# A change to a kernel

A Trainium2 kernel in raw Bass. Each change is traced through the code before it is run; then its result is given, and at the end why.

## The inputs

From the reference program:

~~~python
kernel_name = 'mk_gnn_preln_d1_gnn_r8_3d1fe4'
_drawn_inputs = setup_inputs
def setup_inputs(seed: int=0):
    np.random.seed(seed)
    _w = jnp.asarray
    def _rec_inputs():
        import jax
        import jax.numpy as jnp
        _gk = jax.random.key(seed)
        x = -0.0002117 + 1 * jax.random.normal(jax.random.fold_in(_gk, 1), (12500, 256), jnp.float32)
        src = jax.random.randint(jax.random.fold_in(_gk, 2), (200000,), 0, 12500, jnp.int32)
        dst = jax.random.randint(jax.random.fold_in(_gk, 3), (200000,), 0, 12500, jnp.int32)
        _o = jnp.argsort(dst, stable=True)
        src = src[_o]
        dst = dst[_o]
        return (x, src, dst)
    x, src, dst = _rec_inputs()
    def _L0_gnn_setup():
        import jax, jax.numpy as jnp
        import numpy as np
        N = 12500
        D = 256
        E = 37500
        BN_EPS = 1e-05
        def _batchnorm(x, gamma, beta):
            mean = jnp.mean(x, axis=0)
            var = jnp.var(x, axis=0)
            return (x - mean) * jax.lax.rsqrt(var + BN_EPS) * gamma + beta
        key = jax.random.key(seed)
        ks = jax.random.split(key, 8)
        h = jax.random.normal(ks[0], (N, D), dtype=jnp.float32)
        edge_index = jax.random.randint(ks[1], (2, E), 0, N, dtype=jnp.int64)
        W1 = jax.random.normal(ks[2], (D, 2 * D), dtype=jnp.float32) / np.sqrt(D)
        b1 = jnp.zeros((2 * D,), dtype=jnp.float32)
        g1 = jnp.ones((2 * D,), dtype=jnp.float32)
        bt1 = jnp.zeros((2 * D,), dtype=jnp.float32)
        W2 = jax.random.normal(ks[3], (2 * D, D), dtype=jnp.float32) / np.sqrt(2 * D)
        b2 = jnp.zeros((D,), dtype=jnp.float32)
        g2 = jnp.ones((D,), dtype=jnp.float32)
        bt2 = jnp.zeros((D,), dtype=jnp.float32)
        eps_gin = jnp.zeros((), dtype=jnp.float32)
        return {'h': h, 'edge_index': edge_index, 'W1': W1, 'b1': b1, 'g1': g1, 'bt1': bt1, 'W2': W2, 'b2': b2, 'g2': g2, 'bt2': bt2, 'eps_gin': eps_gin}
    _L0_gnn_all = _L0_gnn_setup()
    _L0_gnn_in = {k: v for k, v in _L0_gnn_all.items() if k in ('W1', 'b1', 'g1', 'bt1', 'W2', 'b2', 'g2', 'bt2', 'eps_gin')}
    del _L0_gnn_all
    return {'x': x, 'src': src, 'dst': dst, 'L0_gnn_W1': _L0_gnn_in['W1'], 'L0_gnn_b1': _L0_gnn_in['b1'], 'L0_gnn_g1': _L0_gnn_in['g1'], 'L0_gnn_bt1': _L0_gnn_in['bt1'], 'L0_gnn_W2': _L0_gnn_in['W2'], 'L0_gnn_b2': _L0_gnn_in['b2'], 'L0_gnn_g2': _L0_gnn_in['g2'], 'L0_gnn_bt2': _L0_gnn_in['bt2'], 'L0_gnn_eps_gin': _L0_gnn_in['eps_gin']}
def setup_inputs(seed=0):
    import zlib
    import numpy as np
    out = dict(_drawn_inputs(seed))
    spreads = {'L0_gnn_b1': (0.0, 0.8),
     'L0_gnn_g1': (1.0, 0.2),
     'L0_gnn_bt1': (0.0, 0.302),
     'L0_gnn_b2': (0.0, 0.8),
     'L0_gnn_g2': (1.0, 0.2),
     'L0_gnn_bt2': (0.0, 0.1)}
    factors = {}
    for name, (base, spread) in spreads.items():
        noise = np.random.default_rng([zlib.crc32(name.encode()), seed]).standard_normal(out[name].shape)
        drawn = base * np.exp(spread * noise) if base else spread * noise
        out[name] = jnp.asarray(drawn.astype(out[name].dtype))
    for name, factor in factors.items():
        out[name] = (out[name] * factor).astype(out[name].dtype)
    return out
~~~

## The kernel

This version passes the check below. Parts that the changes do not touch are left out, as marked.

~~~python
import concourse.bass as bass
from concourse import mybir
from contextlib import ExitStack
P = 128
# ... lines 5 to 15 stand in the diff
BANK = 512
Q = 4
# ... lines 18 to 24 stand in the diff
def build(nc, x, src, dst, W1, b1, g1, bt1, W2, b2, g2, bt2, eps_gin, out):
    f32, i32 = mybir.dt.float32, mybir.dt.int32
    ALU = mybir.AluOpType
    ACT = mybir.ActivationFunctionType
    X = mybir.AxisListType.X
# ... lines 30 to 41 stand in the diff
    REDGE = E % P
# ... lines 43 to 52 stand in the diff
            return ctx.enter_context(nc.sbuf_tensor(name, shape, dt))
        def sem(name):
            return ctx.enter_context(nc.semaphore(name))
        t_dram = nc.dram_tensor("t_T", (NQ, P, FB, QN), f32, kind="Internal").ap()
# ... lines 57 to 64 stand in the diff
        assert TIN_AT >= sum(MAIN[:2])
# ... lines 66 to 90 stand in the diff
        early_ = piece[0]
        first_i = early_[0:SLOTS, 0:P].bitcast(i32)
        first_f = early_[0:SLOTS, P:2 * P]
        row0 = early_[:, 2 * P:3 * P]
        base_f = early_[:, 384:384 + NG]
        sched = early_[:, 384 + NG:384 + 2 * NG].bitcast(i32)
# ... lines 97 to 102 left out
        eps1 = sb("eps1", [P, 1])
        chk = sb("chk", [P, 4])
        flag_f = sb("flag_f", [1, 1])
        flag = sb("flag", [1, 1], i32)
# ... lines 107 to 122 stand in the diff
        x_tail = aggT[:, :, 0:QN]
        rl = [W2s.rearrange("p f d -> p (f d)").rearrange("p (f n) -> p f n", n=QN),
              sb("rl_odd", [P, DB, QN])]
        mv1 = sb("mv1", [P, FB, 2])
        sc1 = sb("sc1", [P, FB])
# ... lines 128 to 133 left out
        ps = ctx.enter_context(nc.psum_tensor("ps", [P, 8, BANK], f32))
        win_ps = [ps[0:W, b, 0:D] for b in (0, 1)]
        winT_ps = ps[:, 2, 0:DB * W].rearrange("p (f w) -> p f w", w=W)
        hT_ps, hT_last = (ps[:, b, 0:D].rearrange("p (f n) -> p f n", n=P) for b in (3, 0))
        t_ps = [ps[:, 4 + m, :] for m in range(FB)]
        tr_ps = [[ps[:, 2 + b, :] for b in (0, 1)], [ps[:, 4 + b, :] for b in (0, 1)]]
        misc_ps = ps[:, 6, :]
# ... lines 141 to 145 left out
        s_ident, s_iota, s_pad, s_zero, s_w = (sem(n) for n in ("s_ident", "s_iota", "s_pad", "s_zero", "s_w"))
        s_apart = sem("s_apart")
        s_first, s_firstf, s_firstT = sem("s_first"), sem("s_firstf"), sem("s_firstT")
        s_tab = [sem("s_tab_src"), sem("s_tab_dst")]
        s_prm, s_par = sem("s_prm"), sem("s_par")
        s_tabf, s_tr, s_trc = ([sem(f"{a}_{b}") for b in ("src", "dst")] for a in ("s_tabf", "s_tr", "s_trc"))
        s_base, s_pre, s_flagT, s_flag = sem("s_base"), sem("s_pre"), sem("s_flagT"), sem("s_flag")
# ... lines 153 to 159 stand in the diff
        s_xt, s_xbn, s_xmv, s_xsd, s_xrs, s_xst, s_hx, s_hT, s_hTc, s_zt, s_t, s_tb, s_tst, s_td = (
            sem(n) for n in ("s_xt", "s_xbn", "s_xmv", "s_xsd", "s_xrs", "s_xst", "s_hx", "s_hT", "s_hTc", "s_zt",
                             "s_t", "s_tb", "s_tst", "s_td"))
        s_bn1, s_bn2, s_root1, s_root2 = sem("s_bn1"), sem("s_bn2"), sem("s_root1"), sem("s_root2")
        s_tin = [sem(f"s_tin{b}") for b in range(2)]
        s_u, s_c, s_y, s_yst = sem("s_u"), sem("s_c"), sem("s_y"), sem("s_yst")
        s_x = [sem(f"s_x{b}") for b in range(XU)]
        s_o = sem("s_o")
        s_rl, s_oT, s_sum = sem("s_rl"), sem("s_oT"), sem("s_sum")
        NTR = ceil(EB, 4)
        ZP, ZW = NZ // 24, NZ // 32
        ZV = ZP + 12 * ZW
        ZA = [ZV, ZV + NZ // 4, ZV + NZ * 5 // 12, NZ]
# ... lines 173 to 180 stand in the diff
        def over(eng, first, n, body):
            for i in range(min(first, n)):
# ... lines 183 to 186 left out
        def chunks(eng, un, n_full, body, tail):
            rounds = n_full // un
            def round_(r):
                for k in range(un):
                    body(r * un + k, k, r)
            if rounds:
                over(eng, 1, rounds, round_)
            for q in range(rounds * un, n_full):
                body(q, q % un, q // un)
            if TAILN:
                tail(n_full, n_full % un, n_full // un)
# ... lines 198 to 203 left out
        def _(sp):
# ... lines 205 to 220 left out
            for a in (b1, g1, bt1, b2, g2, bt2):
                k = a.shape[0] // P
                sp.dma_start(prm[r:r + k, :], a.rearrange("(r c) -> r c", c=P)).then_inc(s_prm, 16)
                r += k
            sp.dma_start(eps1[:, :], eps_gin.partition_broadcast(P)).then_inc(s_prm, 16)
# ... lines 226 to 234 stand in the diff
                    sp.dma_start(t_dram[q, :, :, :], tb[:, :, :]).then_inc(s_td, 16)
                else:
                    sp.dma_start(t_dram[q, :, :, 0:TAILN], tb_last[:, :, :]).then_inc(s_td, 16)
            def load_x(q, rows_=P):
                k, r = q % XU, q // XU
                if r:
                    sp.wait_ge(s_x[k], 16 * r)
# ... lines 242 to 266 stand in the diff
            sp.wait_ge(s_bn1, 5)
            def load_both(q, k, r):
# ... lines 269 to 275 stand in the diff
            at_u, at_tin = U_AT // XW, TIN_AT // XW
            for m, s, v in ((at_tin + 2, s_u, FB * (last[1] + 1)),
                            (at_tin, s_u, FB * (last[0] + 1)),
                            (at_u + 2, s_c, last[1] + 1),
                            (at_u, s_c, last[0] + 1)):
                for q in range(m, min(m + 2, NQF)):
                    sp.wait_ge(s, v)
                    load_x(q)
            if TAILN:
                sp.wait_ge(s_rl, DB)
                load_x(NQF, TAILN // 4)
        @block.gpsimd
        def _(pool):
            nc.gpsimd.memset(tab_i[0][:, EB - 1, :], 0).then_inc(s_pad, 1)
            nc.gpsimd.memset(tab_i[1][:, EB - 1, :], N).then_inc(s_pad, 1)
            nc.gpsimd.memset(ident[:, :], 0.0).then_inc(s_ident, 1)
# ... lines 292 to 318 stand in the diff
                nc.gpsimd.iota(g_iota, pattern=[[1, GW]], base=0, channel_multiplier=0,
                               allow_small_or_imprecise_dtypes=True).then_inc(s_iota, 1)
                with pool.Fori(0, TILES) as t:
                    wait_apart(pool, s_gi, t + 1)
# ... lines 323 to 331 stand in the diff
                                    x_place(q, rows_)).then_inc(s_o, 16)
            chunks(pool, XU, NQF, store_out, lambda q, k, r: store_out(q, k, r, TAILN // 4))
            pool.wait_ge(s_o, 16 * NQ)
        @block.vector
        def _(dve):
            V = nc.vector
            def partial_moments(rows_of, stats, s_stats):
                for r, o in zip(rows_of, stats):
                    last = V.bn_stats(o, r)
                last.then_inc(s_stats, 1)
            def moments(stats, mean_var, s_stats, s_mean, v):
                wait_apart(dve, s_stats, v)
                for o, m in zip(stats, mean_var):
                    last = V.bn_aggr(m, o)
                last.then_inc(s_mean, 1)
            def scale_and_shift(mean, std, shift, s_root, s_inv, s_done, v):
                dve.wait_ge(s_root, v)
                V.reciprocal(std, std).then_inc(s_inv, 1)
                dve.wait_ge(s_inv, v)
                V.scalar_tensor_tensor(shift, mean, -1.0, std, ALU.mult, ALU.mult).then_inc(s_done, 1)
            done = [0]
            def own(instruction):
                done[0] += 1
                instruction.then_inc(s_par, 1)
                dve.wait_ge(s_par, done[0])
            def zero_more(at, n):
                return V.tensor_copy(aggT[:, :, ZP + at * ZW:ZP + (at + n) * ZW], aggT[:, :, ZP:ZP + n * ZW])
            own(V.memset(row0, 0.0))
            own(V.memset(row0[0:1, :], 1.0))
            own(V.memset(aggT[:, :, ZP:ZP + ZW], 0.0))
            own(zero_more(1, 1))
# ... lines 363 to 369 stand in the diff
            dve.wait_ge(s_tab[1], TAB_LOADS)
            V.tensor_copy(tab_f[1], tab_i[1]).then_inc(s_tabf[1], 1)
            zero_more(10, 2).then_inc(s_zero, 1)
            for b in range(NTR):
# ... lines 374 to 440 stand in the diff
            dve.wait_ge(s_pre, 2)
            with dve.If(ok < 1):
                dve.wait_ge(s_iota, 3)
                V.memset(g_nb, 0.0).then_inc(s_gd, 1)
                with dve.Fori(0, TILES) as t:
                    own = t * (4 + 2 * NW) + 1
# ... lines 447 to 470 left out
                dve.wait_ge(s_gd, TILES * (4 + 2 * NW) + 1)
            def add_window(w):
                at = dve.value_load(base_i[0:1, w:w + 1], min_val=0, max_val=NT * P)
                dve.wait_ge(s_wT, w + 1)
                if w >= 1:
# ... lines 476 to 538 stand in the diff
            def batch_norm(stats_, mean_var, gT, btT, scale, shift, tmp, blocks, s_own, s_root, s_stats, v):
                dve.wait_ge(s_stats, v)
                for f in range(blocks):
                    last = V.bn_aggr(mean_var[:, f, :], stats_[:, f, :])
                last.then_inc(s_own, 1)
                dve.wait_ge(s_root, 1)
# ... lines 545 to 571 left out
        def _(act):
            S = nc.scalar
            act.preload_act_table(ACT.Sqrt)
            def zero_step(n):
                S.memzero(aggT[:, :, ZA[n]:ZA[n + 1]]).then_inc(s_zero, 1)
            zero_step(0)
            act.wait_ge(s_tab[0], TAB_LOADS)
            S.copy(tab_f[0], tab_i[0]).then_inc(s_tabf[0], 1)
            zero_step(1)
            for b in range(NTR):
# ... lines 582 to 614 stand in the diff
            def t_and_b1(q, m):
                act.wait_ge(s_t, FB * q + m + 1)
                if 1 <= q < NQF:
                    if m == 0:
                        act.wait_ge(s_td, 16 * q)
                    act.wait_ge(s_tst, FB * (q - 1) + m + 1)
# ... lines 621 to 631 stand in the diff
                with act.Fori(0, TILES) as t:
                    act.wait_ge(s_gv, t + 1)
                    S.activation(g_mv[:, 1:2], g_mv[:, 1:2], ACT.Sqrt, bias=LN_EPS).then_inc(s_gq, 1)
# ... lines 635 to 671 stand in the diff
                t_and_b1(NQF, m)
            def batch_root(mean_var, tmp, s_own, s_root):
                act.wait_ge(s_own, 1)
                S.activation(tmp[:, :], mean_var[:, :, 1], ACT.Sqrt, bias=BN_EPS).then_inc(s_root, 1)
            batch_root(mv1, tmp1, s_bn1, s_root1)
            act.wait_ge(s_bn1, 5)
            def relu1(q, k, r, n=QN):
# ... lines 679 to 681 left out
                for f in range(FB):
                    S.activation(u[:, k % 2, f, 0:n], tin[:, k % 2, f, 0:n], ACT.Relu, bias=sh1[:, f:f + 1],
                                 scale=sc1[:, f:f + 1]).then_inc(s_u, 1)
# ... lines 685 to 695 left out
        def _(pe):
# ... lines 697 to 700 left out
            def table(n, banks):
                pe.wait_ge(s_tabf[n], 1)
                for b in banks:
                    if b >= 2:
                        pe.wait_ge(s_trc[n], b - 1)
                    for m in range(min(4, EB - 4 * b)):
                        last = T.transpose(tr_ps[n][b % 2][:, m * P:(m + 1) * P], tab_f[n][:, 4 * b + m, :],
                                           ident[:, :])
                    last.then_inc(s_tr[n], 1)
            table(1, range(NTR))
# ... lines 711 to 728 stand in the diff
                if w >= 1:
                    pe.wait_ge(s_add, w)
# ... lines 731 to 737 stand in the diff
                hT = hT_ps if c < NT - 1 else hT_last
                for f in range(DB):
                    last = T.transpose(hT[:, f, 0:n], hx[0:n, f * P:(f + 1) * P], ident[0:n, 0:n])
                last.then_inc(s_hT, 1)
            def times_W1(q, m):
                if m == 0:
# ... lines 744 to 756 stand in the diff
            T.transpose(flag_ps, chk[:, 3:4], ident[:, :]).then_inc(s_flagT, 1)
            pe.wait_ge(s_flag, 1)
            ok = pe.value_load(flag[0:1, 0:1], min_val=0, max_val=1)
            with pe.If(ok < 1):
                with pe.Fori(0, TILES) as t:
                    wait_apart(pe, s_gh, t + 1)
                    with pe.Fori(0, NW) as w:
                        pe.wait_ge(s_gm, t * NW + w + 1)
                        for f in range(DB):
# ... lines 766 to 798 stand in the diff
                times_W1(NQF, m)
            def keep_warm(n, bank):
                for _ in range(n):
                    T.matmul(ps[:, bank, 0:P], ident[:, :], ident[:, :], start=True, stop=True)
            keep_warm(26, 1)
            def times_W2(q, k, r, n=QN):
                if at_least(q, 2):
                    pe.wait_ge(s_y, q - 1)
                for m in range(DB):
                    for f in range(FB):
                        if m == 0:
                            pe.wait_ge(s_u, FB * q + f + 1)
                        last = T.matmul(c_ps[k % 2][m][:, 0:n], W2s[:, f, m * P:(m + 1) * P], u[:, k % 2, f, 0:n],
# ... lines 812 to 844 left out
~~~

## The check

Each version is built for the chip and then run in the instruction-level simulator with its race detector on. The run must end, and the outputs must be finite and agree with the reference within bounds. A version can fail by a data race, a semaphore race, a deadlock, NaN or inf, wrong values, a read of memory that it has not written, or a refusal by the build. The simulator fills memory that was never written with NaN and refuses most reads of bytes that still belong to an earlier tile. The race detector takes semaphore waits and drains, with what follows from them, as order. Queue order serves between TensorE's matmuls and transposes, except in the row-tile case below; on another engine it does not order a compute instruction's write after an earlier compute instruction's read, whatever the distance. It also counts as data races, when nothing orders them, two engines on one PSUM bank and 32-partition quadrant, reads included; two matmuls from different row tiles of one tiling mode into one bank and quadrant; and two Pool instructions in which different Q7 cores both read or both write the same 16 partitions, the cores being counted from each operand's start partition. A wait on an engine's compute instruction covers its earlier compute instructions. Most reads of SBUF or PSUM bytes last written under another tensor's name are refused, padding included.

## Change 1, to the kernel above

~~~diff
--- before.py
+++ after.py
@@ -5,11 +5,10 @@
 D = 256
 F = 512
 DB, FB = D // P, F // P
-GT = 4
-GI = 4
+GT = 8
 PG = 2
-WT = GT * GI // PG
-SLOTS = GT * GI
+SLOTS = GT * PG
+RG = 4
 W = 96
 HALF = (W - 1) / 2
 LN_EPS = BN_EPS = 1e-5
@@ -18,7 +17,7 @@
 QN = Q * P
 XU = 8
 XW = Q * D
-X_FIRST = 7
+X_FIRST = 4
 X_EARLY = 16
 def ceil(a, b):
     return -(-a // b)
@@ -30,12 +29,11 @@
     N, E = x.shape[0], src.shape[0]
     NI = ceil(E, P * SLOTS)
     NT = ceil(N, P)
-    assert NI == NT and NI >= 4 and N % 4 == 0 and NI * GI <= BANK
+    assert NI == NT and NI >= 4 and N % 4 == 0 and NI * PG <= BANK
     LASTN = N - P * (NT - 1)
     NG, NE = NI * PG, NI * SLOTS
     TILES = ceil(E, P)
-    HALVES = ceil(TILES, GT)
-    assert ceil(TILES, WT) == NG and SLOTS - (NE - TILES) > WT
+    assert ceil(TILES, GT) == NG
     EB = ceil(NE, P)
     FULLB = E // (P * P)
     RROWS = E // P - FULLB * P
@@ -43,10 +41,9 @@
     NZ = NT * P + W
     GW = max(w for w in range(1, BANK + 1) if N % w == 0)
     NW = N // GW
-    LAG = 2
     NQF, NQ = N // QN, ceil(N, QN)
     TAILN = N - NQF * QN
-    assert LAG == 2 and NT % Q == 2 and TAILN == P + LASTN
+    assert NT % Q == 2 and TAILN == P + LASTN
     ctx = ExitStack()
     with ctx:
         def sb(name, shape, dt=f32):
@@ -57,8 +54,9 @@
         aggT = sb("aggT", [P, DB, NZ])
         n_early, n_w1, n_sel = max(FB * NQ * 6, 384 + 2 * NG + P), DB * F, 2 * GT * W
         n_tb, n_zt = FB * QN, DB * QN
-        ONCE = [n_early, n_w1, n_sel, n_tb, n_zt, D, D, 2 * D]
-        MAIN = [X_FIRST * XW, sum(ONCE), 2 * EB * P + NE, (SLOTS + 2 * GT) * D]
+        WORK = 7 * XW
+        ONCE = [n_early, n_w1, n_sel, n_tb, n_zt, D]
+        MAIN = [WORK, sum(ONCE), 2 * EB * P + NE, 3 * GT * D]
         U_AT = X_EARLY * XW
         TIN_AT = U_AT + 2 * FB * QN
         ST2_AT = TIN_AT + 2 * FB * QN
@@ -66,25 +64,29 @@
         assert NQF * XW <= ST2_AT
         arena = sb("arena", [P, max(sum(MAIN), ST2_AT + DB * NQ * 6)])
         work, once, tables, ring = (arena[:, sum(MAIN[:n]):sum(MAIN[:n + 1])] for n in range(4))
-        assert MAIN[0] >= 4 * EB * P and (DB + FB) * TAILN <= EB * P
+        assert WORK >= max(4 * EB * P, 3 * GT * D + 4 * D) and FB * TAILN <= EB * P and n_zt <= EB * P
         u = arena[:, U_AT:TIN_AT].rearrange("p (b f n) -> p b f n", b=2, n=QN)
         tin = arena[:, TIN_AT:ST2_AT].rearrange("p (b f n) -> p b f n", b=2, n=QN)
         st2 = arena[:, ST2_AT:ST2_AT + DB * NQ * 6].rearrange("p (f s) -> p f s", f=DB)
-        rows = ring[:, 0:SLOTS * D].rearrange("p (s d) -> p s d", d=D)
-        hrow = ring[:, SLOTS * D:].rearrange("p (b s d) -> p b s d", b=2, d=D)
+        rows = [a.rearrange("p (k d) -> p k d", d=D) for a in
+                (ring[:, 0:GT * D], ring[:, GT * D:2 * GT * D], work[:, 0:GT * D], work[:, GT * D:2 * GT * D])]
+        hrow = [a.rearrange("p (k d) -> p k d", d=D) for a in
+                (ring[:, 2 * GT * D:3 * GT * D], work[:, 2 * GT * D:3 * GT * D])]
+        after_hrow = [work[:, 3 * GT * D + n * D:3 * GT * D + (n + 1) * D] for n in range(4)]
         tab_i = [work[:, n * EB * P:(n + 1) * EB * P].bitcast(i32).rearrange("p (b e) -> p b e", e=P) for n in (0, 1)]
         tab_f = [work[:, (2 + n) * EB * P:(3 + n) * EB * P].rearrange("p (b e) -> p b e", e=P) for n in (0, 1)]
         piece = [once[:, sum(ONCE[:n]):sum(ONCE[:n + 1])] for n in range(len(ONCE))]
-        g_row, g_h = work[:, 0:D], work[:, D:2 * D]
-        g_sel = work[:, 2 * D:2 * D + GW]
-        g_iota = work[:, 1024:1024 + GW]
-        g_dst = work[:, 1600:1601]
-        g_stat, g_mv, g_nb = work[:, 1610:1616], work[:, 1620:1622], work[:, 1624:1625]
-        g_idx = work[:, 1632:1633].bitcast(i32)
+        spare = piece[3]
+        g_row, g_h = spare[:, 0:D], spare[:, D:2 * D]
+        g_sel = spare[:, 2 * D:2 * D + GW]
+        g_iota = spare[:, 1024:1024 + GW]
+        g_dst = spare[:, 1600:1601]
+        g_stat, g_mv, g_nb = spare[:, 1610:1616], spare[:, 1620:1622], spare[:, 1624:1625]
+        g_idx = spare[:, 1632:1633].bitcast(i32)
         src_i = tables[:, 0:EB * P].bitcast(i32)
         dst_f = tables[:, EB * P:2 * EB * P]
         rel = tables[:, 2 * EB * P:2 * EB * P + NE]
-        rel_g = rel.rearrange("p (g k) -> p g k", k=WT)
+        rel_g = rel.rearrange("p (g k) -> p g k", k=GT)
         idx = sb("idx", [P, SLOTS], i32)
         base_i = sb("base_i", [1, NG], i32)
         sel = piece[2].rearrange("p (b k w) -> p b k w", b=2, w=W)
@@ -107,16 +109,15 @@
         st = sb("st", [P, 2, GT, 6])
         mv = sb("mv", [P, 2, GT, 2])
         nb = sb("nb", [P, 2, GT])
-        xt = piece[5]
+        xt = (piece[5], after_hrow[2])
         xst = sb("xst", [P, 6])
         xmv = sb("xmv", [P, 2])
         xnb = sb("xnb", [P, 1])
-        hx = piece[6]
-        zt = piece[4].rearrange("p (f n) -> p f n", n=QN)
+        hx = after_hrow[3]
+        zt = [a.rearrange("p (f n) -> p f n", n=QN) for a in (piece[4], tables[:, EB * P:EB * P + n_zt])]
         tb = piece[3].rearrange("p (f n) -> p f n", n=QN)
-        zt_last = tables[:, 0:DB * TAILN].rearrange("p (f n) -> p f n", n=TAILN)
-        tb_last = tables[:, DB * TAILN:(DB + FB) * TAILN].rearrange("p (f n) -> p f n", n=TAILN)
-        win_sb = [piece[7][0:W, b * D:(b + 1) * D] for b in (0, 1)]
+        tb_last = tables[:, 0:FB * TAILN].rearrange("p (f n) -> p f n", n=TAILN)
+        win_sb = [a[0:W, :] for a in after_hrow[0:2]]
         W1s = piece[1].rearrange("p (k n) -> p k n", n=F)
         W2s = sb("W2s", [P, FB, D])
         st1 = piece[0][:, 0:FB * NQ * 6].rearrange("p (f s) -> p f s", f=FB)
@@ -153,7 +154,7 @@
         s_gd, s_gi, s_gr, s_gs, s_gh, s_gm, s_gp, s_gv, s_gq, s_gend = (
             sem(n) for n in ("s_gd", "s_gi", "s_gr", "s_gs", "s_gh", "s_gm", "s_gp", "s_gv", "s_gq", "s_gend"))
         s_idx = sem("s_idx")
-        s_rows = [sem(f"s_rows{j}") for j in range(GI)]
+        s_rows = [sem(f"s_rows{r}") for r in range(RG)]
         s_bn, s_mv, s_sd, s_rstd, s_st, s_h, s_sel, s_agg, s_add = (
             sem(n) for n in ("s_bn", "s_mv", "s_sd", "s_rstd", "s_st", "s_h", "s_sel", "s_agg", "s_add"))
         s_ev, s_wT = sem("s_ev"), sem("s_wT")
@@ -173,8 +174,8 @@
         def wait_apart(eng, s, value):
             eng.wait_ge(s, value)
             eng.sem_inc(s_apart, 1)
-        def tiles_of(i, j):
-            return GT if not isinstance(i, int) or i < NI - 1 else max(0, min(GT, TILES - (i * GI + j) * GT))
+        def tiles_of(g):
+            return min(GT, TILES - g * GT)
         TAB_LOADS = 16 * (bool(FULLB) + bool(RROWS) + bool(REDGE))
         def at_least(i, least):
             return not isinstance(i, int) or i >= least
@@ -226,9 +227,11 @@
             sp.dma_start(W1s[:, :, :], W1.rearrange("(k p) n -> p k n", p=P)).then_inc(s_w, 16)
             sp.dma_start(W2s[:, :, :], W2.rearrange("(k p) n -> p k n", p=P)).then_inc(s_w, 16)
             def load_node_tile(c, n=P):
-                if at_least(c, 1):
-                    sp.wait_ge(s_hx, c)
-                sp.dma_start(xt[0:n, :], x[bass.ds(c * P, n), :]).then_inc(s_xt, 16)
+                if c == 1:
+                    sp.wait_ge(s_add, 1)
+                if c >= 2:
+                    sp.wait_ge(s_hx, c - 1)
+                sp.dma_start(xt[c % 2][0:n, :], x[bass.ds(c * P, n), :]).then_inc(s_xt, 16)
             def store_t(q):
                 sp.wait_ge(s_tb, FB * (q + 1))
                 if q < NQF:
@@ -242,25 +245,23 @@
                 sp.dma_start(x_place(q, rows_),
                              x[q * QN:q * QN + rows_ * 4, :].rearrange("(p b k) d -> p b (k d)", b=2, k=2)
                              ).then_inc(s_x[k], 16)
-            load_node_tile(0)
-            for c in range(1, NT - 1):
-                load_node_tile(c)
-                if c >= Q + LAG and c % Q == LAG:
-                    store_t((c - Q - LAG) // Q)
-            load_node_tile(NT - 1, LASTN)
-            for q in range(min(X_FIRST, NQF)):
-                load_x(q)
+            for c in range(NT):
+                load_node_tile(c, P if c < NT - 1 else LASTN)
+                if c > 2 * Q and c % Q == 1:
+                    store_t((c - 2 * Q - 1) // Q)
             def load_t(q, k, r, n=QN):
                 if at_least(q, 2):
                     sp.wait_ge(s_u, FB * (q - 1))
                 sp.dma_start(tin[:, k % 2, :, 0:n],
                              t_dram[bass.ds(q, 1), :, :, 0:n].rearrange("c p f n -> p (c f) n")
                              ).then_inc(s_tin[k % 2], 16)
-            sp.wait_ge(s_agg, HALVES)
+            sp.wait_ge(s_add, NG)
             sp.wait_ge(s_td, 16 * (NQF - 1))
             ahead = min(2, NQF - 1)
             for q in range(ahead):
                 load_t(q, q, 0)
+            for q in range(X_FIRST):
+                load_x(q)
             store_t(NQF - 1)
             store_t(NQF)
             sp.wait_ge(s_td, 16 * NQ)
@@ -269,7 +270,7 @@
                 if at_least(q, ahead):
                     load_t(q, k, r)
                 if isinstance(q, int):
-                    for m in range(X_FIRST + 2 * q, min(X_FIRST + 2 * q + 2, X_EARLY, NQF)):
+                    for m in range(X_FIRST + q, min(X_FIRST + q + 1, X_EARLY, NQF)):
                         load_x(m)
             chunks(sp, 8, NQF, load_both, lambda q, k, r: load_t(q, k, r, TAILN))
             last = [NQ - 1 - (NQ - 1 - b) % 2 for b in (0, 1)]
@@ -292,27 +293,27 @@
             pool.wait_ge(s_ident, 1)
             nc.gpsimd.affine_select(out=ident[:, :], in_=ident[:, :], compare_op=ALU.not_equal, fill=1.0, base=0,
                                     pattern=[[-1, P]], channel_multiplier=1).then_inc(s_ident, 1)
-            nc.gpsimd.iota(sched, pattern=[[P, NI], [0, PG]], base=P * (1 - LAG),
+            nc.gpsimd.iota(sched, pattern=[[P, NI], [0, PG]], base=-P,
                            channel_multiplier=0).then_inc(s_iota, 1)
             nc.gpsimd.iota(iota_w[:, :], pattern=[[1, W]], base=0, channel_multiplier=0,
                            allow_small_or_imprecise_dtypes=True).then_inc(s_iota, 1)
             nc.gpsimd.memset(aggT[:, :, 0:ZP], 0.0).then_inc(s_zero, 1)
-            def gather(i):
-                for j in range(GI):
-                    g = i * GI + j
-                    tiles = tiles_of(i, j)
-                    if not tiles:
-                        continue
-                    if at_least(i, 1):
-                        pool.wait_ge(s_h, g - GI + 1)
-                    wait_apart(pool, s_idx, g + 1)
-                    for k in range(tiles):
-                        s = j * GT + k
-                        nc.gpsimd.indirect_dma_start(
-                            out=rows[:, s, :], out_offset=None, in_=x[:, :],
-                            in_offset=bass.IndirectOffsetOnAxis(ap=idx[:, s:s + 1], axis=0)).then_inc(s_rows[j], 16)
-            gather(0)
-            gather(1)
+            def gather(g):
+                if g == 0:
+                    wait_apart(pool, s_idx, 1)
+                if g == PG:
+                    pool.wait_ge(s_trc[1], NTR)
+                    wait_apart(pool, s_trc[0], NTR)
+                if g >= RG:
+                    wait_apart(pool, s_h, g - RG + 1)
+                for k in range(tiles_of(g)):
+                    t = g * GT + k
+                    at = idx[:, t:t + 1] if g < PG else src_i[:, t:t + 1]
+                    nc.gpsimd.indirect_dma_start(
+                        out=rows[g % RG][:, k, :], out_offset=None, in_=x[:, :],
+                        in_offset=bass.IndirectOffsetOnAxis(ap=at, axis=0)).then_inc(s_rows[g % RG], 16)
+            for g in range(RG):
+                gather(g)
             pool.wait_ge(s_flag, 1)
             ok = pool.value_load(flag[0:1, 0:1], min_val=0, max_val=1)
             with pool.If(ok < 1):
@@ -323,9 +324,8 @@
                     nc.gpsimd.indirect_dma_start(
                         out=g_row, out_offset=None, in_=x[:, :],
                         in_offset=bass.IndirectOffsetOnAxis(ap=g_idx, axis=0)).then_inc(s_gr, 16)
-            for i in range(2, NI - 1):
-                gather(i)
-            gather(NI - 1)
+            for g in range(RG, NG):
+                gather(g)
             def store_out(q, k, r, rows_=P):
                 pool.wait_ge(s_sum, q + 1)
                 nc.gpsimd.dma_start(out[bass.ds(q * QN, rows_ * 4), :].rearrange("(p b k) d -> p b (k d)", b=2, k=2),
@@ -363,7 +363,7 @@
             dve.wait_ge(s_first, 16)
             V.tensor_copy(first_f, first_i).then_inc(s_firstf, 1)
             dve.wait_ge(s_firstT, 1)
-            V.tensor_copy(idx[:, :], misc_ps[:, 0:SLOTS]).then_inc(s_idx, GI)
+            V.tensor_copy(idx[:, :], misc_ps[:, 0:SLOTS]).then_inc(s_idx, 1)
             own(zero_more(2, 2))
             own(zero_more(4, 4))
             zero_more(8, 2).then_inc(s_zero, 1)
@@ -374,67 +374,55 @@
                 w = min(4, EB - 4 * b) * P
                 dve.wait_ge(s_tr[1], b + 1)
                 V.tensor_copy(dst_f[:, 4 * b * P:4 * b * P + w], tr_ps[1][b % 2][:, 0:w]).then_inc(s_trc[1], 1)
-            def statistics(i, j):
-                dve.wait_ge(s_rows[j], 64 * i + 16 * tiles_of(i, j))
-                partial_moments([rows[:, j * GT + k, :] for k in range(GT)], [st[:, j % 2, k, :] for k in range(GT)],
+            def statistics(g):
+                n, v = tiles_of(g), g // RG * GT + tiles_of(g)
+                dve.wait_ge(s_rows[g % RG], 16 * v)
+                partial_moments([rows[g % RG][:, k, :] for k in range(n)], [st[:, g % 2, k, :] for k in range(n)],
                                 s_bn)
-            def mean_and_var(i, j):
-                g, r = i * GI + j, j % 2
-                if at_least(g, 2):
+            def mean_and_var(g):
+                if g >= 2:
                     dve.wait_ge(s_h, g - 1)
-                moments([st[:, r, k, :] for k in range(GT)], [mv[:, r, k, :] for k in range(GT)], s_bn, s_mv, g + 1)
-            def scale(i, j):
-                r = j % 2
-                scale_and_shift(mv[:, r, :, 0], mv[:, r, :, 1], nb[:, r, :], s_sd, s_rstd, s_st, i * GI + j + 1)
-            def selection(i, j):
-                g = i * GI + j
+                n = tiles_of(g)
+                moments([st[:, g % 2, k, :] for k in range(n)], [mv[:, g % 2, k, :] for k in range(n)], s_bn, s_mv,
+                        g + 1)
+            def one_over(std, s_root, s_inv, v):
+                dve.wait_ge(s_root, v)
+                V.reciprocal(std, std).then_inc(s_inv, 1)
+            def shift_of(mean, std, shift, s_inv, s_done, v):
+                dve.wait_ge(s_inv, v)
+                V.scalar_tensor_tensor(shift, mean, -1.0, std, ALU.mult, ALU.mult).then_inc(s_done, 1)
+            def inverse(g):
+                one_over(mv[:, g % 2, :, 1], s_sd, s_rstd, g + 1)
+            def shift(g):
+                shift_of(mv[:, g % 2, :, 0], mv[:, g % 2, :, 1], nb[:, g % 2, :], s_rstd, s_st, g + 1)
+            def selection(g):
                 if g >= 2:
                     dve.wait_ge(s_agg, g - 1)
-                V.tensor_tensor(sel[:, j % 2, :, :],
-                                rel[:, bass.ds(g * GT, GT)].unsqueeze(2).to_broadcast([P, GT, W]),
+                V.tensor_tensor(sel[:, g % 2, :, :],
+                                rel[:, g * GT:(g + 1) * GT].unsqueeze(2).to_broadcast([P, GT, W]),
                                 iota_w[:, :].unsqueeze(1).to_broadcast([P, GT, W]), ALU.is_equal).then_inc(s_sel, 1)
-            def next_rows(i, j):
-                V.tensor_copy(idx[:, j * GT:(j + 1) * GT],
-                              src_i[:, bass.ds((i + 1) * SLOTS + j * GT, GT)]).then_inc(s_idx, 1)
-            statistics(0, 0)
-            mean_and_var(0, 0)
+            statistics(0)
+            mean_and_var(0)
             dve.wait_ge(s_base, 1)
             own(V.tensor_scalar(base_f, misc_ps[:, 0:NG], HALF, None, ALU.add))
             dve.wait_ge(s_iota, 2)
-            own(V.tensor_tensor(rel_g, dst_f[:, 0:NE].rearrange("p (g k) -> p g k", k=WT),
-                                base_f.unsqueeze(2).to_broadcast([P, NG, WT]), ALU.subtract))
-            scale(0, 0)
-            dve.wait_ge(s_trc[0], NTR)
-            next_rows(0, 0)
+            own(V.tensor_tensor(rel_g, dst_f[:, 0:NE].rearrange("p (g k) -> p g k", k=GT),
+                                base_f.unsqueeze(2).to_broadcast([P, NG, GT]), ALU.subtract))
             own(V.tensor_scalar(iota_w[:, :], iota_w[:, :], -HALF, None, ALU.add))
-            selection(0, 0)
-            statistics(0, 1)
-            mean_and_var(0, 1)
+            selection(0)
             own(V.tensor_tensor(base_f, base_f, sched, ALU.subtract))
-            scale(0, 1)
-            next_rows(0, 1)
-            selection(0, 1)
-            statistics(0, 2)
-            mean_and_var(0, 2)
             own(V.tensor_reduce(chk[:, 0:1], rel, X, ALU.max, apply_absolute_value=True))
             own(V.tensor_reduce(chk[:, 1:2], base_f, X, ALU.min))
             own(V.tensor_scalar(chk[:, 2:3], chk[:, 0:1], -1.0, 2 * HALF, ALU.mult, ALU.add))
             V.tensor_reduce(chk[:, 3:4], chk[:, 1:3], X, ALU.min).then_inc(s_pre, 1)
-            scale(0, 2)
-            next_rows(0, 2)
-            selection(0, 2)
-            statistics(0, 3)
-            mean_and_var(0, 3)
+            statistics(1)
             dve.wait_ge(s_flagT, 2)
             own(V.tensor_reduce(flag_f[:, :], flag_ps, X, ALU.min))
             V.tensor_scalar(flag[:, :], flag_f[:, :], HALF, None, ALU.is_ge).then_inc(s_flag, 1)
             V.tensor_copy(prmT[:, :], prm_ps).then_inc(s_par, 1)
             V.tensor_scalar(eps1[:, :], eps1[:, :], 1.0, None, ALU.add).then_inc(s_par, 1)
             dve.wait_ge(s_par, done[0] + 2)
-            scale(0, 3)
-            next_rows(0, 3)
             V.tensor_copy(base_i[:, :], misc_ps[0:1, 0:NG]).then_inc(s_pre, 1)
-            selection(0, 3)
             dve.wait_ge(s_flag, 1)
             ok = dve.value_load(flag[0:1, 0:1], min_val=0, max_val=1)
             dve.wait_ge(s_zero, 6)
@@ -476,63 +464,68 @@
                     dve.wait_ge(s_add, w)
                 z = aggT[:, :, bass.ds(at, W)]
                 V.tensor_tensor(z, z, winT_ps, ALU.add).then_inc(s_add, 1)
-            def statistics_node_tile(c, n=P):
+            def rows_of_node_tile(c):
+                return P if c < NT - 1 else LASTN
+            def statistics_node_tile(c):
+                n = rows_of_node_tile(c)
                 dve.wait_ge(s_xt, 16 * c + 16)
-                partial_moments([xt[0:n, :]], [xst[0:n, :]], s_xbn)
-            def mean_and_var_node_tile(c, n=P):
+                partial_moments([xt[c % 2][0:n, :]], [xst[0:n, :]], s_xbn)
+            def mean_and_var_node_tile(c):
+                n = rows_of_node_tile(c)
+                if c >= 1:
+                    dve.wait_ge(s_hx, c)
                 moments([xst[0:n, :]], [xmv[0:n, :]], s_xbn, s_xmv, c + 1)
-            def scale_node_tile(c, n=P):
-                scale_and_shift(xmv[0:n, 0:1], xmv[0:n, 1:2], xnb[0:n, :], s_xsd, s_xrs, s_xst, c + 1)
-            def z_tile(c, added, n=P):
+            def inverse_node_tile(c):
+                n = rows_of_node_tile(c)
+                one_over(xmv[0:n, 1:2], s_xsd, s_xrs, c + 1)
+            def shift_node_tile(c):
+                n = rows_of_node_tile(c)
+                shift_of(xmv[0:n, 0:1], xmv[0:n, 1:2], xnb[0:n, :], s_xrs, s_xst, c + 1)
+            def z_tile(c):
+                n, q, at = rows_of_node_tile(c), c // Q, c % Q * P
                 dve.wait_ge(s_hT, c + 1)
-                dve.wait_ge(s_add, added)
-                if c % Q == 0 and Q <= c < NQF * Q:
-                    dve.wait_ge(s_t, FB * (c // Q))
-                at = (c % Q) * P
-                z, hT = zt if c < NQF * Q else zt_last, hT_ps if c < NT - 1 else hT_last
-                V.scalar_tensor_tensor(z[:, :, at:at + n], hT[:, :, 0:n], eps1[:, 0:1],
+                dve.wait_ge(s_add, min(PG * (c + 2), NG))
+                if q >= 2 and c % Q == 0:
+                    dve.wait_ge(s_t, FB * (q - 1))
+                hT = hT_ps if c < NT - 1 else hT_last
+                V.scalar_tensor_tensor(zt[q % 2][:, :, at:at + n], hT[:, :, 0:n], eps1[:, 0:1],
                                        aggT[:, :, c * P:c * P + n], ALU.mult, ALU.add).then_inc(s_zt, 1)
             def t_stats(q, m):
                 dve.wait_ge(s_tb, FB * q + m + 1)
                 t = tb if q < NQF else tb_last
                 V.bn_stats(st1[:, m, q * 6:q * 6 + 6], t[:, m, :]).then_inc(s_tst, 1)
-            def iteration(i):
-                a, c = i - LAG + 1, i - LAG
-                q = (i - LAG) // Q - 1
-                for j in range(GI):
-                    if not tiles_of(i, j):
-                        continue
-                    statistics(i, j)
-                    if j == 0:
-                        statistics_node_tile(a)
-                    mean_and_var(i, j)
-                    if j == 0:
-                        mean_and_var_node_tile(a)
-                    selection(i, j)
-                    if i < NI - 1:
-                        next_rows(i, j)
-                    scale(i, j)
-                    if j == 0:
-                        scale_node_tile(a)
-                    if j == 1:
-                        add_window(PG * i - 1)
-                        if c >= 0:
-                            z_tile(c, PG * i)
-                    if j == 3:
-                        add_window(PG * i)
-                    if q >= 0 and c % Q == 0:
-                        for m in ((0,), (1, 2), (3,), ())[j]:
-                            t_stats(q, m)
-            add_window(0)
-            for i in range(1, NI):
-                iteration(i)
-            statistics_node_tile(NT - 1, LASTN)
-            mean_and_var_node_tile(NT - 1, LASTN)
+            def step(g):
+                if 2 <= g < NG:
+                    statistics(g)
+                if g % 2 == 0:
+                    statistics_node_tile(g // 2 - 1)
+                if g >= 3:
+                    add_window(g - 3)
+                inverse(g - 1)
+                if g % 2 == 1 and g >= 3:
+                    inverse_node_tile((g - 3) // 2)
+                if g < NG:
+                    selection(g)
+                shift(g - 1)
+                if g % 2 == 1 and g >= 3:
+                    shift_node_tile((g - 3) // 2)
+                if g < NG:
+                    mean_and_var(g)
+                if g % 2 == 0:
+                    mean_and_var_node_tile(g // 2 - 1)
+                    if g >= 6:
+                        z_tile((g - 6) // 2)
+                q, m = divmod(g - 2 * PG * Q + 1, PG * Q)
+                if q >= 0 and m < FB:
+                    t_stats(q, m)
+            for g in range(1, NG + 1):
+                step(g)
+            inverse_node_tile(NT - 1)
+            shift_node_tile(NT - 1)
             add_window(NG - 2)
-            scale_node_tile(NT - 1, LASTN)
             add_window(NG - 1)
-            z_tile(NT - 2, NG)
-            z_tile(NT - 1, NG, LASTN)
+            z_tile(NT - 2)
+            z_tile(NT - 1)
             for q in (NQF - 1, NQF):
                 for m in range(FB):
                     t_stats(q, m)
@@ -582,33 +575,38 @@
                 w = min(4, EB - 4 * b) * P
                 act.wait_ge(s_tr[0], b + 1)
                 S.copy(src_i[:, 4 * b * P:4 * b * P + w], tr_ps[0][b % 2][:, 0:w]).then_inc(s_trc[0], 1)
-            def root(i, j):
-                act.wait_ge(s_mv, i * GI + j + 1)
-                var = mv[:, j % 2, :, 1]
+            def root(g):
+                act.wait_ge(s_mv, g + 1)
+                var = mv[:, g % 2, :, 1]
                 S.activation(var, var, ACT.Sqrt, bias=LN_EPS).then_inc(s_sd, 1)
-            def root_node_tile(c, n=P):
+            def rows_of_node_tile(c):
+                return P if c < NT - 1 else LASTN
+            def root_node_tile(c):
+                n = rows_of_node_tile(c)
                 act.wait_ge(s_xmv, c + 1)
                 S.activation(xmv[0:n, 1:2], xmv[0:n, 1:2], ACT.Sqrt, bias=LN_EPS).then_inc(s_xsd, 1)
-            def normalise(i, j):
-                g, r = i * GI + j, j % 2
+            def normalise(g):
                 act.wait_ge(s_st, g + 1)
-                if at_least(g, 2):
+                if g >= 2:
                     act.wait_ge(s_agg, g - 1)
-                for k in range(GT):
-                    last = S.activation(hrow[:, r, k, :], rows[:, j * GT + k, :], ACT.Relu,
-                                        bias=nb[:, r, k:k + 1], scale=mv[:, r, k, 1:2])
+                for k in range(tiles_of(g)):
+                    last = S.activation(hrow[g % 2][:, k, :], rows[g % RG][:, k, :], ACT.Relu,
+                                        bias=nb[:, g % 2, k:k + 1], scale=mv[:, g % 2, k, 1:2])
                 last.then_inc(s_h, 1)
-            def norm_node_tile(c, n=P):
+            def norm_node_tile(c):
+                n = rows_of_node_tile(c)
                 act.wait_ge(s_xst, c + 1)
-                if at_least(c, 1):
+                if c >= 1:
                     act.wait_ge(s_hT, c)
-                S.activation(hx[0:n, :], xt[0:n, :], ACT.Relu, bias=xnb[0:n, :], scale=xmv[0:n, 1:2]).then_inc(s_hx, 1)
-            def keep_hT(c, n=P):
+                S.activation(hx[0:n, :], xt[c % 2][0:n, :], ACT.Relu, bias=xnb[0:n, :], scale=xmv[0:n, 1:2]
+                             ).then_inc(s_hx, 1)
+            def keep_hT(c):
+                n = rows_of_node_tile(c)
                 act.wait_ge(s_zt, c + 1)
                 hT = hT_ps if c < NT - 1 else hT_last
                 S.copy(aggT[:, :, c * P:c * P + n], hT[:, :, 0:n]).then_inc(s_hTc, 1)
             def keep_window(w):
-                act.wait_ge(s_agg, min(GI // PG * (w + 1), HALVES))
+                act.wait_ge(s_agg, w + 1)
                 if w >= 2:
                     act.wait_ge(s_wT, w - 1)
                 S.copy(win_sb[w % 2], win_ps[w % 2]).then_inc(s_ev, 1)
@@ -621,11 +619,8 @@
                 t, n = (tb, QN) if q < NQF else (tb_last, TAILN)
                 S.activation(t[:, m, :], t_ps[m][:, 0:n], ACT.Identity, bias=b1T[:, m:m + 1], scale=1.0
                              ).then_inc(s_tb, 1)
-            for j in range(GI):
-                root(0, j)
-                if j == 2:
-                    zero_step(2)
-                normalise(0, j)
+            root(0)
+            zero_step(2)
             act.wait_ge(s_flag, 1)
             ok = act.value_load(flag[0:1, 0:1], min_val=0, max_val=1)
             with act.If(ok < 1):
@@ -635,37 +630,28 @@
                     act.wait_ge(s_gs, t + 1)
                     S.activation(g_h, g_row, ACT.Relu, bias=g_nb, scale=g_mv[:, 1:2]).then_inc(s_gh, 1)
                 act.wait_ge(s_gend, 1)
-            def iteration(i):
-                a, c = i - LAG + 1, i - LAG
-                q = (i - LAG) // Q - 1
-                for j in range(GI):
-                    if not tiles_of(i, j):
-                        continue
-                    root(i, j)
-                    if j == 0:
-                        root_node_tile(a)
-                    normalise(i, j)
-                    if j == 0:
-                        norm_node_tile(a)
-                        keep_window(PG * i - 1)
-                    if q >= 0 and c % Q == 0:
-                        for m in ((1, 2), (3,), (), ())[j]:
-                            t_and_b1(q, m)
-                    if j == 2:
-                        if c >= 0:
-                            keep_hT(c)
-                        keep_window(PG * i)
-                    if j == 3 and c >= 0 and c % Q == Q - 1:
-                        t_and_b1(c // Q, 0)
-            keep_window(0)
-            for i in range(1, NI):
-                iteration(i)
+            def step(g):
+                if g >= 2:
+                    keep_window(g - 2)
+                normalise(g - 1)
+                if g < NG:
+                    root(g)
+                if g % 2 == 0:
+                    root_node_tile(g // 2 - 1)
+                    if g >= 6:
+                        keep_hT((g - 6) // 2)
+                elif g >= 3:
+                    norm_node_tile((g - 3) // 2)
+                q, m = divmod(g - 2 * PG * Q + 2, PG * Q)
+                if q >= 0 and m < FB:
+                    t_and_b1(q, m)
+            for g in range(1, NG + 1):
+                step(g)
             keep_window(NG - 1)
-            root_node_tile(NT - 1, LASTN)
-            norm_node_tile(NT - 1, LASTN)
+            norm_node_tile(NT - 1)
             t_and_b1(NQF - 1, 0)
             keep_hT(NT - 2)
-            keep_hT(NT - 1, LASTN)
+            keep_hT(NT - 1)
             for m in range(1, FB):
                 t_and_b1(NQF - 1, m)
             for m in range(FB):
@@ -711,18 +697,17 @@
             table(0, range(1))
             pe.wait_ge(s_trc[1], NTR)
             pe.wait_ge(s_par, 2)
-            T.matmul(misc_ps[:, 0:NG], row0, dst_f[:, 0:NE:WT], start=True, stop=True).then_inc(s_base, 1)
+            T.matmul(misc_ps[:, 0:NG], row0, dst_f[:, 0:NE:GT], start=True, stop=True).then_inc(s_base, 1)
             table(0, range(1, NTR))
-            def aggregate(i, j):
-                g, w, r = i * GI + j, i * PG + j // 2, j % 2
-                if r == 0 and w >= 2:
-                    pe.wait_ge(s_ev, w - 1)
+            def aggregate(g):
+                if g >= 2:
+                    pe.wait_ge(s_ev, g - 1)
                 pe.wait_ge(s_sel, g + 1)
                 pe.wait_ge(s_h, g + 1)
-                ends = r == 1 or g == HALVES - 1
-                for k in range(GT):
-                    last = T.matmul(win_ps[w % 2], sel[:, r, k, :], hrow[:, r, k, :],
-                                    start=r == 0 and k == 0, stop=ends and k == GT - 1)
+                n = tiles_of(g)
+                for k in range(n):
+                    last = T.matmul(win_ps[g % 2], sel[:, g % 2, k, :], hrow[g % 2][:, k, :],
+                                    start=k == 0, stop=k == n - 1)
                 last.then_inc(s_agg, 1)
             def transpose_window(w):
                 pe.wait_ge(s_ev, w + 1)
@@ -731,7 +716,8 @@
                 for f in range(DB):
                     last = T.transpose(winT_ps[:, f, :], win_sb[w % 2][:, f * P:(f + 1) * P], ident[0:W, 0:W])
                 last.then_inc(s_wT, 1)
-            def transpose_h(c, n=P):
+            def transpose_h(c):
+                n = P if c < NT - 1 else LASTN
                 pe.wait_ge(s_hx, c + 1)
                 if 1 <= c < NT - 1:
                     pe.wait_ge(s_hTc, c)
@@ -744,13 +730,11 @@
                     pe.wait_ge(s_zt, min(Q * (q + 1), NT))
                 if q >= 1:
                     pe.wait_ge(s_tb, FB * (q - 1) + m + 1)
-                z, n = (zt, QN) if q < NQF else (zt_last, TAILN)
+                n = QN if q < NQF else TAILN
                 for k in range(DB):
-                    last = T.matmul(t_ps[m][:, 0:n], W1s[:, k, m * P:(m + 1) * P], z[:, k, :],
+                    last = T.matmul(t_ps[m][:, 0:n], W1s[:, k, m * P:(m + 1) * P], zt[q % 2][:, k, 0:n],
                                     start=k == 0, stop=k == DB - 1)
                 last.then_inc(s_t, 1)
-            aggregate(0, 0)
-            aggregate(0, 1)
             pe.wait_ge(s_prm, 16 * 7)
             T.transpose(prm_ps, prm[:, :], ident[0:18, 0:18]).then_inc(s_flagT, 1)
             pe.wait_ge(s_pre, 1)
@@ -766,33 +750,22 @@
                             last = T.matmul(g_ps[:, f, 0:GW], g_h[:, f * P:(f + 1) * P], g_sel, start=True, stop=True)
                         last.then_inc(s_gp, 1)
                 pe.wait_ge(s_gend, 1)
-            def iteration(i):
-                c = i - LAG
-                for j in range(GI):
-                    if not tiles_of(i, j):
-                        continue
-                    if c >= 0 and j == 0:
-                        transpose_h(c)
-                    aggregate(i, j)
-                    if j == 0:
-                        transpose_window(PG * i - 1)
-                        if c >= Q and c % Q == 0:
-                            times_W1(c // Q - 1, 3)
-                    if j == 2:
-                        transpose_window(PG * i)
-                    if c >= 0 and c % Q == Q - 1 and i < NI - 1:
-                        for m in ((), (), (0,), (1, 2))[j]:
-                            times_W1(c // Q, m)
+            def step(g):
+                if g % 2 == 1 and g >= 5:
+                    transpose_h((g - 5) // 2)
+                if g >= 2:
+                    transpose_window(g - 2)
+                aggregate(g - 1)
+                q, m = divmod(g - 2 * PG * Q + 3, PG * Q)
+                if q >= 0 and m < FB:
+                    times_W1(q, m)
             pe.wait_ge(s_w, 32)
-            aggregate(0, 2)
-            transpose_window(0)
-            aggregate(0, 3)
-            for i in range(1, NI):
-                iteration(i)
+            for g in range(1, NG + 1):
+                step(g)
+            times_W1(NQF - 1, 0)
             transpose_h(NT - 2)
-            times_W1(NQF - 1, 0)
             transpose_window(NG - 1)
-            transpose_h(NT - 1, LASTN)
+            transpose_h(NT - 1)
             for m in range(1, FB):
                 times_W1(NQF - 1, m)
             for m in range(FB):
~~~

### Trace

1. Hunks in order.
   - Constants: GT 8, SLOTS 16, RG 4, X_FIRST 7→4; LAG, GI and WT go.
   - Arena: `rows` and `hrow` become lists over `ring` and `work`; `after_hrow` holds `win_sb`, `xt[1]` and `hx`; the fallback scratch moves to `piece[3]`; `zt` is doubled into the `dst_f` part of `tables`; `tb_last` goes onto `src_i`. `st`, `mv` and `nb` double.
   - `s_rows` is per ring slot; `tiles_of(g)`.
   - SP: `load_node_tile`, the place of `store_t`, the x loads moved after `s_add`, and the rate in `load_both`.
   - Pool: `gather(g)` takes offsets from `src_i`.
   - DVE, ACT and PE: prologue, and one `step(g)` for g = 1..196. `s_idx` increments by 1.

2. Sizes. NI = NT = 98, NG = 196, TILES = 1563, EB = 13, NQF = 24, NQ = 25, TAILN = 212, `tiles_of(195)` = 3. ONCE = 904+1024+1536+2048+1024+256 = 6792; MAIN = 7168+6792+4896+6144 = 25000 floats, the same total as before. WORK ≥ 3·2048+1024 = 7168 holds exactly. The other tensors grow by 72 floats (288 bytes). Some tensors are declared on omitted lines, so an exact byte total cannot be formed. The visible large ones are arena 100000, `aggT` 101120, `W2s` 4096, `rl_odd` 4096 and `ident` 512 if it is a full tensor. With the small ones that is about 212,200 of about 212,800 usable bytes, so no overflow is shown.

3. Do gathers overwrite the index tables? `rows[2]` and `rows[3]` cover work 0..4096, where `tab_i` and part of `tab_f[0]` live. `if g == PG:` waits for `s_trc[1]` and `s_trc[0]` at NTR = 4, which follow the transposes and the casts. The same waits cover `src_i` as offsets. `hrow[1]` (4096..6144) is written by ACT after `s_st` ≥ 2, which follows DVE's `s_tr[1]` waits and ACT's own `s_tr[0]` waits. Closed.

4. Ring reuse: `gather(4)` waits `s_h` ≥ 1, so `normalise(0)` has read `rows[0]`, and `s_st` put DVE's statistics before that. Totals on `s_rows`: g=0 waits 128, g=4 waits 256, g=195 waits 16·(48·8+3) = 6192, each the full sum of what has been issued. No later group can fill the count early.

5. Same-engine hazards on DVE. `statistics(g)` rewrites `st[g%2]`, read by `bn_aggr` of g−2. Step g−1 ran `inverse(g-2)`, which waited `s_sd`, behind `s_mv` of g−2; ordered. `mv` is protected by `s_h` ≥ g−1, `xst` by `s_xsd`, and `xmv` and `xnb` by `s_hx` ≥ c. Group 195 leaves slots 3..7 with old finite values that no matmul uses.

6. The loop g = 1..196 for cycles. DVE step g needs PE and ACT of step g−1: `add_window(g-3)` from PE g−1, `inverse(g-1)` from `root(g-1)`. ACT step g needs DVE step g (`s_st` g) and PE g−1, and at odd g ≥ 5 also `transpose_h`, the first call of PE step g. PE step g needs `s_ev` g−1 and `s_h` g from ACT g. At g=6, `z_tile(0)` wants `s_add` 4, and windows 0..3 have been issued. At g=196, `z_tile(95)` wants 194, and windows 0..193 have been. `times_W1(q,0)` at g=13+8q wants `s_zt` 4q+4, reached at DVE step 8q+12. No cycle there.

7. Tail of that phase: PE `transpose_window(195)` wants `s_ev` 196 (ACT's `keep_window(195)`, first after the loop) and `s_add` 195. `transpose_h(97)` into bank 0 follows it, so window 194 has left bank 0. SP's stores run c=9→0 to c=97→22, and `t_and_b1(23,0)` wants `s_td` 368 = 16·23. Met.

8. `zt[1]` over `dst_f`: the reads for `rel` end at an `own` wait, and the PE read ends at `s_base`. `tb_last` lies over `src_i` columns 0..847, whose gathers ended long before `t_and_b1(24, m)`. Both hold.

9. Removed `aggregate(0,0)` ahead of the `prm_ps` transpose: it used to put DVE's read of bank 6 before that write. If `prm_ps` lies in `misc_ps`, that would now be unordered, but its definition is on an omitted line. The point stays open, and the verdict does not use it.

10. Now the x loads. Every x tile 0..23 needs one `load_x`. The first `load_x` loop gives 0..3. The last loop, with `at_u` = 16 and `at_tin` = 20, gives 22,23, 20,21, 18,19, 16,17. Tiles 4..15 can come only from `load_both`: `for m in range(X_FIRST + q, min(X_FIRST + q + 1, X_EARLY, NQF))`, one per trip, under `if isinstance(q, int)`.

11. For which q is that guard true? `chunks(sp, 8, NQF, ...)` has un = 8 and rounds = 3, with no remainder (24 = 3·8). `over(eng, 1, rounds, round_)` unrolls `range(min(1, 3))`, so r = 0 and q = 0..7 as Python ints. The rest of `over` is on an omitted line, but the guard itself, `at_least` and `bass.ds(q, 1)` exist because later rounds carry a loop register, so q = r·8+k is not an int there. Trips: q=0 loads 4, q=3 loads 7, q=7 loads 11. Rounds 1 and 2 load nothing. Tiles 12..15 are never issued.

12. The old rate as a check: 7+2q with two per trip gives 7,8 at q=0 and 15 at q=4, so eight int trips covered 7..15. The new rate needs q up to 11 to reach 15.

13. Consequence. `load_x(22)` has k = 6, r = 2, and `sp.wait_ge(s_x[k], 16 * r)` wants `s_x[6]` ≥ 32. Only tile 6 has incremented it, to 16; tile 14 was to add the rest. SP comes to this after its `s_u` wait and stops. Tiles 22, 23 and all later SP loads never start. Pool's final `s_o` wait of 16·25 needs every output summed, and the sums for 12..15 have no x data, so the other queues starve too.

14. Weighing: the missing loads are certain on every schedule, provided the later rounds of `over` run on a register, which the guard attests. The `prm_ps` bank is a mere possibility met earlier. The layout and the step pipeline hold. Forecast: the run stops with SP waiting for ever on `s_x[6]`.

Verdict before the run: it deadlocks (chance of passing: 8 in 100).

### Result

The version failed with a semaphore race.

~~~text
SemaphoreRace: SP (I-73) increments semaphore 149:s_xt from 32 to 48 and is not ordered after DVE (I-6025)'s wait for it >= 32, which can be met by SP (I-71) (incremented it to 32) and also by this update: on hardware the wait may pass after either.
~~~

## Trying a fix

The message names two SP loads on `s_xt`: I-71, node tile 1, raises it to 32, and I-73, tile 2, from 32 to 48. DVE's I-6025 is the `>= 32` wait of `statistics_node_tile(1)`. The new `sp.wait_ge(s_hx, c - 1)` lets tile 2 start after tile 0 is normalised, while tile 1 is still in flight. Its increments can thus fill tile 1's count. A repair must separate the counts: one semaphore per `xt` buffer keeps the double buffering, since tile c+2 waits for tile c's normalisation. Two points of the trace are taken up too: `load_both` never issues x tiles 12 to 15 (step 11), so two loads per trip return; and `prm_ps`, whose bank step 9 left open, is written only after `s_pre`, behind DVE's read of bank 6.

~~~diff
--- before.py
+++ after.py
@@ -163,4 +163,5 @@
                              "s_t", "s_tb", "s_tst", "s_td"))
         s_bn1, s_bn2, s_root1, s_root2 = sem("s_bn1"), sem("s_bn2"), sem("s_root1"), sem("s_root2")
+        s_xt = [s_xt, sem("s_xt_odd")]
         s_tin = [sem(f"s_tin{b}") for b in range(2)]
         s_u, s_c, s_y, s_yst = sem("s_u"), sem("s_c"), sem("s_y"), sem("s_yst")
@@ -232,5 +233,5 @@
                 if c >= 2:
                     sp.wait_ge(s_hx, c - 1)
-                sp.dma_start(xt[c % 2][0:n, :], x[bass.ds(c * P, n), :]).then_inc(s_xt, 16)
+                sp.dma_start(xt[c % 2][0:n, :], x[bass.ds(c * P, n), :]).then_inc(s_xt[c % 2], 16)
             def store_t(q):
                 sp.wait_ge(s_tb, FB * (q + 1))
@@ -271,5 +272,5 @@
                     load_t(q, k, r)
                 if isinstance(q, int):
-                    for m in range(X_FIRST + q, min(X_FIRST + q + 1, X_EARLY, NQF)):
+                    for m in range(X_FIRST + 2 * q, min(X_FIRST + 2 * q + 2, X_EARLY, NQF)):
                         load_x(m)
             chunks(sp, 8, NQF, load_both, lambda q, k, r: load_t(q, k, r, TAILN))
@@ -469,5 +470,5 @@
             def statistics_node_tile(c):
                 n = rows_of_node_tile(c)
-                dve.wait_ge(s_xt, 16 * c + 16)
+                dve.wait_ge(s_xt[c % 2], 16 * (c // 2) + 16)
                 partial_moments([xt[c % 2][0:n, :]], [xst[0:n, :]], s_xbn)
             def mean_and_var_node_tile(c):
@@ -737,6 +738,6 @@
                 last.then_inc(s_t, 1)
             pe.wait_ge(s_prm, 16 * 7)
+            pe.wait_ge(s_pre, 1)
             T.transpose(prm_ps, prm[:, :], ident[0:18, 0:18]).then_inc(s_flagT, 1)
-            pe.wait_ge(s_pre, 1)
             T.transpose(flag_ps, chk[:, 3:4], ident[:, :]).then_inc(s_flagT, 1)
             pe.wait_ge(s_flag, 1)
~~~

Tile c+2 is issued only after `s_hx` c+1, hence after DVE's wait for tile c, and no other load touches that buffer's semaphore. Even and odd totals are 16 per load. Trips q = 0 to 5 load x tiles 4 to 15, after `s_bn1`, so tile 22's wait for 32 can be met. DVE reaches `s_pre` 1 without PE's later transposes, so moving that wait closes no cycle. The risk is a left-out use of `s_xt` or another race hidden by the first. Chance of passing: 77 in 100.

The patched version passed the check.

The run confirms that the race on `s_xt` is gone; the patched version was not run on a chip. The split counts cure the fault and keep the double buffering. "A repair must separate the counts" is too strong: waiting for `s_hx` ≥ c again would also order them. The `prm_ps` move guesses at a left-out line, and "never issues x tiles 12 to 15" rests on the left-out rest of `over`. Neither hunk was tested alone. They give up the one-load rate and the transpose's overlap with DVE's checks.

## Why change 1 failed

The deciding rule is in the Trainium skill's page on DMA: with two DMAs in flight on one semaphore, early engine completions of the later one can fill the count for the earlier. That page reports stale partitions seen on trn2, so a chip can be harmed: DVE may take statistics of an `xt[1]` not yet fully landed (not run). Before the change there was one `xt`, and `sp.wait_ge(s_hx, c)` put each load behind the previous tile's normalisation and hence behind DVE's wait for it.

The trace in hindsight. No step visited `s_xt`. Step 4 made exactly this test for `s_rows`, and step 5 covered `xst`, `xmv` and `xnb`, but the DMA target that went from one buffer to two, `xt = (piece[5], after_hrow[2])`, kept one semaphore. The trace never examined its guard, so step 14's "The layout and the step pipeline hold" was false as to the counts on `s_xt`.

Step 14 therefore forecast a possible later event, SP waiting for ever on `s_x[6]`. As the account of how this version fails, that forecast and the deadlock verdict were false. The counts of steps 10 to 13 hold on recount if later rounds of `over` use a register, which is likely but unprinted. The hang was never seen in a run: the race was reported first, and the patched version loads tiles 4 to 15 within the eight unrolled trips.

Step 9 rightly left the bank of `prm_ps` open. The patched version orders that transpose behind `s_pre`, so its pass does not settle whether the order was needed.

To carry over. When a DMA target goes from one buffer to two and the guard loosens from c to c − 1, look at each wait that counts only the earlier load on a shared completion semaphore. The later load must be ordered after that wait, or after the increments that the wait counts. Ordering the reuse of the bytes does not order the counts.
